# A change to a kernel

A Trainium2 kernel in raw Bass. Each change is traced through the code before it is run; then its result is given, and at the end why.

## The inputs

From the reference program:

~~~python
kernel_name = 'mk_decoder_preln_d1_seqx_r8_5c9738'
~~~

The reference program's inputs, by name, type and shape:

~~~text
x: float32 [4, 512, 128]
ctx_1024: float32 [4, 77, 128]
L0_attn_Wu: float32 [256, 128]
L0_attn_bu: float32 [256]
L0_attn_Wv: float32 [256, 128]
L0_attn_bv: float32 [256]
L0_attn_Wo: float32 [128, 256]
L0_attn_bo: float32 [128]
L0_attn_zero: float32 [8, 1]
L0_attn_pos: float32 [8, 255]
L0_xattn_Wq: float32 [128, 16, 64]
L0_xattn_Wk: float32 [128, 16, 64]
L0_xattn_Wv: float32 [128, 16, 64]
L0_xattn_Wo: float32 [16, 64, 128]
L0_xattn_proj: float32 [128, 64]
L0_ffn_router_w: float32 [8, 128]
L0_ffn_w_gate: float32 [8, 256, 128]
L0_ffn_w_up: float32 [8, 256, 128]
L0_ffn_w_down: float32 [8, 128, 256]
~~~

## The kernel

This version passes the check below. Parts that the changes do not touch are left out, as marked.

~~~python
import concourse.bass as bass
from concourse import mybir
from contextlib import ExitStack
F32 = mybir.dt.float32
F32R = mybir.dt.float32r
BF16 = mybir.dt.bfloat16
I32 = mybir.dt.int32
U32 = mybir.dt.uint32
ALU = mybir.AluOpType
ACT = mybir.ActivationFunctionType
AX = mybir.AxisListType
P = 128
NB = 4
POS = 512
TPB = POS // P
TILES = NB * TPB
D1 = 256
MH, MHD = 8, 32
CTX = 77
H, DH, M = 16, 64, 128
HA = P + 2
G = 4
NG = H // G
UNITS = H // 2
LAG = 3
E, HID = 8, 256
TOKENS = NB * POS
TOPK = 2
CAP = TOKENS
ROW = P + 2
PAD_ROW = E * CAP
BLOCKS = 40
RING = 8
EBITS = 3
LN_EPS = 1e-5
RMS_EPS = 1e-8
RELU_EPS = 1e-3
RATIO = float(M) ** -0.5
NO_DEST = TOPK * TOKENS
def decoder_kernel(nc, x, ctxT, wuv, bu, bv, woaT, bo, coef, wkv, wqo, projT, router, wgu, wd,
                   out, xs, ys):
    with ExitStack() as ctx:
        def sb(name, shape, dt=F32, stack=ctx):
            return stack.enter_context(nc.sbuf_tensor(name, shape, dt))
        def sem(name):
            return ctx.enter_context(nc.semaphore(name))
        X = sb("X", [P, TILES, P])
        y2T_hi = sb("y2T_hi", [P, NB, POS], F32R)
        y2T_lo = sb("y2T_lo", [P, NB, POS], F32R)
        feat_hi = sb("feat_hi", [P, H * M], F32R)
        feat_lo = sb("feat_lo", [P, H * M], F32R)
        kvw_hi = sb("kvw_hi", [P, NB, H * HA], F32R)
        kvw_lo = sb("kvw_lo", [P, NB, H * HA], F32R)
        router_sb = sb("router_sb", [P, E])
        outT = sb("outT", [P, POS])
        y2 = sb("y2", [P, TPB, P])
        ident = sb("ident", [P, P])
        stats = sb("stats", [P, TILES, 6])
        moments = sb("moments", [P, TILES, 2])
        moments_b = sb("moments_b", [P, TPB, 2])
        rstd = sb("rstd", [P, TPB])
        var_eps = sb("var_eps", [P, TPB])
        p_mhalf = sb("p_mhalf", [P, TILES])
        iota_e = sb("iota_e", [P, E])
        tri = sb("tri", [P, E, E])
        before = sb("before", [P, P], BF16)
        ones_bf = sb("ones_bf", [P, P], BF16)
        dest = sb("dest", [P, NB, TOPK, TPB], I32)
        seq = sb("seq", [1, BLOCKS])
        pad_row = sb("pad_row", [P, ROW])
        base = sb("base", [P, E])
        table = sb("table", [1, BLOCKS], I32)
        word_of = sb("word_of", [1, BLOCKS // RING], I32)
        shifts = sb("shifts", [1, BLOCKS // RING, RING])
        with ExitStack() as first:
            def sa(name, shape, dt=F32):
                return sb(name, shape, dt, first)
            projT_sb = sa("projT_sb", [DH, M])
            wkv_sb = sa("wkv_sb", [P, H, P])
            wqo_sb = sa("wqo_sb", [P, H, P])
            wvo_hi = sa("wvo_hi", [P, H * P], F32R)
            wvo_lo = sa("wvo_lo", [P, H * P], F32R)
            ctxT_sb = sa("ctxT_sb", [P, NB * CTX])
            ctxT_hi = sa("ctxT_hi", [P, NB * CTX], F32R)
            ctxT_lo = sa("ctxT_lo", [P, NB * CTX], F32R)
            kp = sa("kp", [CTX, 2, G * M])
            vw = sa("vw", [CTX, 2, G, HA])
            wuv_hi = sa("wuv_hi", [P, 2 * D1], F32R)
            wuv_lo = sa("wuv_lo", [P, 2 * D1], F32R)
            woa_sb = sa("woa_sb", [P, 2, P])
            woa_hi = sa("woa_hi", [P, 2, P], F32R)
            woa_lo = sa("woa_lo", [P, 2, P], F32R)
            bias_v = sa("bias_v", [P, 2])
            bias_u = sa("bias_u", [P, 2])
            bias_o = sa("bias_o", [P, 1])
            coef_sb = sa("coef_sb", [P, 2, NB])
            xn = sa("xn", [P, TPB, P])
            xnT_hi = sa("xnT_hi", [P, POS], F32R)
            xnT_lo = sa("xnT_lo", [P, POS], F32R)
            v_hist = sa("v_hist", [P, NB, 2, POS])
            u_sb = sa("u_sb", [P, 2, POS])
            acc = sa("acc", [P, 2, 2, POS])
            wuv_sb = acc[:, 1, 0, :]
            o_hi = sa("o_hi", [P, 2, POS], F32R)
            o_lo = sa("o_lo", [P, 2, POS], F32R)
            ln1 = sa("ln1", [P, 9, TILES])
            p_half = sa("p_half", [P, TILES])
            p_mone = sa("p_mone", [P, TILES])
        V_EPS, RSTD, STD, RMS, INV, SCALE, ONE_RSTD, NEG_SHIFT, SHIFT = range(9)
        wgu_hi = sb("wgu_hi", [P, E, 2 * HID], F32R)
        wgu_lo = sb("wgu_lo", [P, E, 2 * HID], F32R)
        wd_hi = sb("wd_hi", [P, E, HID], F32R)
        wd_lo = sb("wd_lo", [P, E, HID], F32R)
        with ExitStack() as second:
            def sc(name, shape, dt=F32):
                return sb(name, shape, dt, second)
            relu_z = sc("relu_z", [P, 2, POS])
            q = sc("q", [P, 2, POS])
            q_hi = sc("q_hi", [P, 4, POS], F32R)
            q_lo = sc("q_lo", [P, 4, POS], F32R)
            rden = sc("rden", [P, 2, TPB])
            wgu_raw = sc("wgu_raw", [P, 2, 2 * HID])
            wd_raw = sc("wd_raw", [P, 2, HID])
            rows = sc("rows", [P, TOPK, TPB, ROW])
            y3T = sc("y3T", [P, POS])
            l_max = sc("l_max", [P, TPB])
            l_sub = sc("l_sub", [P, TPB, E])
            l_exp = sc("l_exp", [P, TPB, E])
            l_sum = sc("l_sum", [P, TPB])
            prob = sc("prob", [P, TPB, E])
            top_v = sc("top_v", [P, TPB, 8])
            top_i = sc("top_i", [P, TPB, 8], U32)
            top_f = sc("top_f", [P, TPB, TOPK])
            chosen = sc("chosen", [P, TPB, TOPK, E])
            taken = sc("taken", [P, TPB, E], BF16)
            w_sum = sc("w_sum", [P, TPB])
            slot_e = sc("slot_e", [P, TPB, E])
            slot_k = sc("slot_k", [P, TPB, TOPK, E])
            slot_f = sc("slot_f", [P, TPB, TOPK])
            slot_i = sc("slot_i", [P, TPB, TOPK], I32)
            t_cnt = sc("t_cnt", [1, E], I32)
            t_nb = sc("t_nb", [1, E])
            t_prod = sc("t_prod", [1, E, E])
            t_end = sc("t_end", [1, E])
            t_start = sc("t_start", [1, E])
            t_val = sc("t_val", [1, E])
            t_ge = sc("t_ge", [1, 2, BLOCKS, E])
            t_oh = sc("t_oh", [1, BLOCKS, E])
            t_mul = sc("t_mul", [1, 2, BLOCKS, E])
            t_sum = sc("t_sum", [1, 3, BLOCKS])
        xb = sb("xb", [P, RING, ROW])
        meta = sb("meta", [P, RING, 2], I32)
        xT_hi = sb("xT_hi", [P, RING, P], F32R)
        xT_lo = sb("xT_lo", [P, RING, P], F32R)
        silu_g = sb("silu_g", [P, 2, HID])
        hid = sb("hid", [P, 2, HID])
        hT_hi = sb("hT_hi", [P, 2, HID], F32R)
        hT_lo = sb("hT_lo", [P, 2, HID], F32R)
        yo = sb("yo", [P, RING, P])
        y_back = sb("y_back", [P, TOPK, NB, POS])
        bank = [ctx.enter_context(nc.psum_tensor(f"bank{i}", [P, POS], F32)) for i in range(2)]
        num = ctx.enter_context(nc.psum_tensor("num", [P, TPB, POS], F32))
        bank += [num[:, i, :] for i in range(4)]
        bank += [ctx.enter_context(nc.psum_tensor(f"bank{i}", [P, POS], F32)) for i in (6, 7)]
        bank = [b if i in (2, 3, 4, 5) else b[:, :] for i, b in enumerate(bank)]
        uv_bank, kv_bank, ks_bank, o_bank, t_bank = bank[0:2], bank[2:4], bank[4:6], bank[6], bank[7]
        fold_bank = uv_bank + ks_bank
        z_bank = bank[0:2]
        ld_x = [sem(f"ld_x{n}") for n in range(NB)]
        ld_proj, ld_wqo, ld_ctx, ld_wuv = map(sem, ("ld_proj", "ld_wqo", "ld_ctx", "ld_wuv"))
        ld_wkv = [sem(f"ld_wkv{g}") for g in range(NG)]
        ld_small, ld_woa = map(sem, ("ld_small", "ld_woa"))
# ... lines 173 to 190 left out
        t_full, t_free = sem("t_full"), sem("t_free")
        conv_step, o_prod, o_hi_done, o_lo_done = sem("conv_step"), sem("o_prod"), sem("o_hi_done"), sem("o_lo_done")
        o_full, outT_done = sem("o_full"), sem("outT_done")
        ln2_stats, ln2_moments, ln2_step, y2_done, y2T_hi_done = map(sem, ("ln2_stats", "ln2_moments", "ln2_step", "y2_done", "y2T_hi_done"))
        z_full, relu_done, q_done, q_hi_done, q_lo_done, q_lo_late = map(
            sem, ("z_full", "relu_done", "q_done", "q_hi_done", "q_lo_done", "q_lo_late"))
        num_done, rden_done, att_done = sem("num_done"), sem("rden_done"), sem("att_done")
        tb_full = sem("tb_full")
        ln3_stats, ln3_moments, ln3_step, y3_done, y3T_done, y3_twice = map(
            sem, ("ln3_stats", "ln3_moments", "ln3_step", "y3_done", "y3T_done", "y3_twice"))
        logits_full, exp_done, rank_full = sem("logits_full"), sem("exp_done"), sem("rank_full")
        route = sem("route")
        dest_done, sent = sem("dest_done"), sem("sent")
        moe_hi_done, moe_split = sem("moe_hi_done"), sem("moe_split")
        table_step = sem("table_step")
        ld_xb = [sem(f"ld_xb{j}") for j in range(RING)]
        meta_done, tx_full, xT_hi_done, xT_lo_done = map(sem, ("meta_done", "tx_full", "xT_hi_done", "xT_lo_done"))
        gu_full, silu_done, hid_done = sem("gu_full"), sem("silu_done"), sem("hid_done")
        th_full, hT_hi_done, hT_lo_done = sem("th_full"), sem("hT_hi_done"), sem("hT_lo_done")
        dn_full, yo_done = sem("dn_full"), sem("yo_done")
        y_sent = [sem(f"y_sent{j}") for j in range(RING)]
        ld_y = [sem(f"ld_y{n}") for n in range(NB)]
        add_step = sem("add_step")
        stored = sem("stored")
        block = ctx.enter_context(nc.Block())
        def t_job(kind, n):
            order = [("xn", 0)]
            for m in range(1, NB):
                order += [("xn", m), ("out", m - 1), ("y2", m - 1)]
            order += [("out", NB - 1), ("y2", NB - 1)]
            return order.index((kind, n))
        def split_matmul(ps, a_hi, a_lo, b_hi, b_lo, start=True, stop=True):
            nc.tensor.matmul(ps, a_hi, b_hi, start=start, stop=False)
            nc.tensor.matmul(ps, a_hi, b_lo, start=False, stop=False)
            return nc.tensor.matmul(ps, a_lo, b_hi, start=False, stop=stop)
        def batch(t, n):
            return t[:, n, :] if isinstance(n, int) else t[:, bass.ds(n, 1), :].rearrange("p a c -> p (a c)")
        def tile_of(n, t):
            return X[:, TPB * n + t, :] if isinstance(n, int) else \
                X[:, bass.ds(n * TPB + t, 1), :].rearrange("p a c -> p (a c)")
        xs_blocks = xs.rearrange("(a p) c -> p a c", p=P)
        x_view = x.rearrange("n (t p) d -> n p t d", p=P)
        out_view = out.rearrange("n (t p) d -> n p t d", p=P)
        ys_view = ys.rearrange("(k n t p) d -> k n p t d", k=TOPK, n=NB, p=P)
        FILL_ROWS = xs_blocks.shape[1]
        CONSTS = 16 + RING
        PE_OUT, PE_Y2, ACT_Y2, DVE_Y2, POOL_LN2 = 1, 5, 5, 2, 2
        POOL_NORM = 3
        SCATTER = (13, 13, 14, 15)
        LATE_LO = (13, 14, 15)
        EARLY_LO = H - len(LATE_LO)
        DVE_NORM = 1
        DVE_ROUTE = (3, 4, 5, 5, 6, 6, 7, 7, 9, 9)
        ACT_Y3 = 6
        ACT_EXP = 8
        PE_Y3, PE_LOGITS, PE_RANKS = 6, 7, 12
        ROUTE_STEPS = 24
        TAKEN_STEP = 16
        FILLS = 3 * 16
        TABLE_STEPS = 17
        LN1_STEPS = 10
        tx_bank, gu_bank, th_bank, dn_bank = bank[6:8], bank[0:2], bank[2:4], bank[4:6]
        def wait_past(eng, semaphore, value):
            if not isinstance(value, int) or value > 0:
                eng.wait_ge(semaphore, value)
        def wait_lo(eng, n, h):
            if h < 0:
                n, h = n - 1, h + H
            if isinstance(n, int) and n < 0:
                return
            if h in LATE_LO:
                eng.wait_ge(q_lo_late, n * len(LATE_LO) + LATE_LO.index(h) + 1)
            else:
                eng.wait_ge(q_lo_done, n * EARLY_LO + h + 1)
        def over_batches(eng, body, end):
            body(0, None)
            with eng.Fori(1, NB) as n:
                body(n, n - 1)
            end()
        def wait_alone(eng, semaphore, value):
            eng.wait_ge(semaphore, value)
            if not isinstance(value, int):
                eng.sem_inc(waits_passed, 1)
        def pipeline(eng, stages, window=None):
            depth = max(lag for lag, _ in stages)
            def tick(i, j):
                for lag, fn in stages:
                    s = i * RING + (j - lag)
                    if not isinstance(s, int) or 0 <= s < BLOCKS:
                        fn(s, (j - lag) % RING, i + (j - lag) // RING, *((j - lag,) if window else ()))
            if window:
                window(0)
            for j in range(RING):
# ... lines 284 to 294 left out
        def _(sp):
# ... lines 296 to 299 left out
            sp.dma_start(wqo_sb[:, :, :], wqo).then_inc(ld_wqo, 16)
            sp.dma_start(wuv_sb, wuv).then_inc(ld_wuv, 16)
            for dst, src in ((bias_v[:, :], bv), (bias_u[:, :], bu), (bias_o[:, :], bo), (coef_sb[:, :, :], coef)):
                sp.dma_start(dst, src).then_inc(ld_small, 16)
            sp.dma_start(router_sb[:, :], router).then_inc(ld_small, 16)
# ... lines 305 to 319 left out
            def load_block(s, j, reused):
                row = sp.value_load(table[0:1, bass.ds(s, 1)], min_val=0, max_val=PAD_ROW)
                if reused:
                    sp.wait_ge(tx_full, s - RING + 1)
                    sp.wait_ge(meta_done, s - RING + 1)
                sp.dma_start(xb[:, j, :], xs[bass.ds(row, P), :]).then_inc(ld_xb[j], 16)
# ... lines 326 to 341 left out
        def _(pool):
            g = nc.gpsimd
            made = []
            def const(ins):
                ins.then_inc(consts, 1)
                made.append(ins)
# ... lines 348 to 396 left out
            def split(dst_hi, dst_lo, src, done, count):
                g.tensor_copy(dst_hi, src).then_inc(done, 1)
                pool.wait_ge(done, count + 1)
                g.tensor_tensor(dst_lo, src, dst_hi, ALU.subtract).then_inc(done, 1)
            pool.wait_ge(ld_woa, 16)
            split(woa_hi[:, :, :], woa_lo[:, :, :], woa_sb[:, :, :], woa_split, 0)
            def ln_rstd(var_ap, step_sem, count):
                g.tensor_scalar(var_eps[:, :], var_ap, LN_EPS, None, ALU.add).then_inc(step_sem, 1)
                pool.wait_ge(step_sem, count + 1)
                g.tensor_tensor(rstd[:, :], var_eps[:, :], p_mhalf[:, 0:TPB], ALU.pow).then_inc(step_sem, 1)
            def ln2(n):
                pool.wait_ge(ln2_moments, TPB * (n + 1))
                ln_rstd(moments_b[:, :, 1], ln2_step, 2 * n)
            for n in range(NB):
# ... lines 411 to 416 left out
                                    ALU.mult, ALU.add).then_inc(shortcut_done, 1)
                if n + 1 < NB:
                    pool.wait_ge(t_full, t_job("xn", n) + 1)
                    for t in range(TPB * (n + 1), TPB * (n + 2)):
                        g.tensor_scalar(xn[:, t % TPB, :], X[:, t, :], moments[:, t, 0:1], ln1[:, SCALE, t:t + 1],
                                        ALU.subtract, ALU.mult).then_inc(xn_done, 1)
                if n:
                    ln2(n - 1)
                pool.wait_ge(o_hi_done, n + 1)
                g.tensor_tensor(o_lo[:, :, :], acc[:, n % 2, :, :], o_hi[:, :, :], ALU.subtract).then_inc(o_lo_done, 1)
            pool.wait_ge(filled, FILLS)
            def third_norm(m):
                wait_alone(pool, ln3_moments, m * TPB + TPB)
                g.tensor_scalar(var_eps[:, :], moments_b[:, :, 1], LN_EPS, None, ALU.add).then_inc(ln3_step, 1)
                if not isinstance(m, int) or m > 0:
                    wait_alone(pool, sent, m * 16 * TOPK * TPB)
                pool.wait_ge(ln3_step, m * 2 + 1)
                g.tensor_tensor(rstd[:, :], var_eps[:, :], p_mhalf[:, 0:TPB], ALU.pow).then_inc(ln3_step, 1)
                g.tensor_copy(rows[:, :, :, P].bitcast(I32),
                              batch4(dest, m).rearrange("p a k t -> p (a k) t")).then_inc(dest_done, 1)
            def batch4(t, m):
                return t[:, m:m + 1, :, :] if isinstance(m, int) else t[:, bass.ds(m, 1), :, :]
            def scatter(m, t):
                if t == 0:
                    pool.wait_ge(dest_done, m + 1)
                    pool.sem_inc(waits_passed, 1)
                    wait_alone(pool, y3_twice, m + 1)
                    wait_alone(pool, route, m * ROUTE_STEPS + ROUTE_STEPS + 1)
                for k in range(TOPK):
                    g.indirect_dma_start(
                        out=xs, out_offset=bass.IndirectOffsetOnAxis(ap=slot_i[:, t, k:k + 1], axis=0),
                        in_=rows[:, k, t, :], in_offset=None).then_inc(sent, 16)
            def attention(n, m):
                for k in range(H):
                    if m is None and k == POOL_LN2:
                        ln2(NB - 1)
                    if m is not None and k == POOL_NORM:
                        third_norm(m)
                    for t in range(TPB):
                        if m is not None and k == SCATTER[t]:
                            scatter(m, t)
                    if k not in LATE_LO:
                        f = n * H + k
                        pool.wait_ge(q_hi_done, f + 1)
                        wait_past(pool, num_done, (f - 3) * TPB)
                        g.tensor_tensor(q_lo[:, k % 4, :], q[:, k % 2, :], q_hi[:, k % 4, :], ALU.subtract).then_inc(q_lo_done, 1)
                    if m is None and k % 2 == 0:
                        e = k // 2
                        pool.wait_ge(moe_hi_done, 2 * e + 2)
                        g.tensor_tensor(wgu_lo[:, e, :], wgu_raw[:, e % 2, :], wgu_hi[:, e, :], ALU.subtract).then_inc(moe_split, 1)
                        g.tensor_tensor(wd_lo[:, e, :], wd_raw[:, e % 2, :], wd_hi[:, e, :], ALU.subtract).then_inc(moe_split, 1)
            def last_routing():
                third_norm(NB - 1)
                for t in range(TPB):
                    scatter(NB - 1, t)
                pool.wait_ge(sent, NB * 16 * TOPK * TPB)
                pool.sem_inc(waits_passed, 1)
            over_batches(pool, attention, last_routing)
            def take_meta(s, j, turn):
                wait_alone(pool, ld_xb[j], turn * 16 + 16)
                if not isinstance(s, int):
                    wait_alone(pool, y_sent[j], turn * 16)
                g.tensor_copy(meta[:, j, :], xb[:, j, P:P + 2].bitcast(I32)).then_inc(meta_done, 1)
            def send(s, j, turn):
                wait_alone(pool, yo_done, s + 1)
                g.indirect_dma_start(
                    out=ys, out_offset=bass.IndirectOffsetOnAxis(ap=meta[:, j, 0:1], axis=0),
                    in_=yo[:, j, :], in_offset=None, bounds_check=NO_DEST - 1, oob_is_err=False).then_inc(y_sent[j], 16)
            pipeline(pool, [(0, take_meta), (3, send)])
        @block.scalar
        def _(act):
            a = nc.scalar
            for n in range(NB):
                act.dma_start(X[:, TPB * n:TPB * (n + 1), :], x_view[n, :, :, :]).then_inc(ld_x[n], 16)
            a.preload_act_table(ACT.Silu)
            def copy(dst, src, **kw):
                return a.activation(dst, src, ACT.Copy, **kw)
            for g in range(NG):
                act.wait_ge(wk_full, g + 1)
                copy(feat_hi[:, POS * g:POS * (g + 1)], fold_bank[g], scale=RATIO).then_inc(wk_hi_done, 1)
            act.wait_ge(ld_ctx, 16)
            copy(ctxT_hi[:, :], ctxT_sb[:, :]).then_inc(ctx_hi_done, 1)
            for g in range(NG):
                act.wait_ge(wvo_full, g + 1)
                copy(wvo_hi[:, POS * g:POS * (g + 1)], fold_bank[g]).then_inc(wvo_hi_done, 1)
            act.wait_ge(ld_wuv, 16)
            copy(wuv_hi[:, :], wuv_sb).then_inc(wuv_hi_done, 1)
            act.wait_ge(ld_small, 16 * 5)
            act.wait_ge(consts, CONSTS)
            def y2T_high(n):
                act.wait_ge(t_full, t_job("y2", n) + 1)
                copy(y2T_hi[:, n, :], t_bank).then_inc(y2T_hi_done, 1)
            def mixer_output(n):
                act.wait_ge(o_full, n + 1)
                if n:
                    act.wait_ge(t_full, t_job("out", n - 1) + 1)
                a.activation(outT[:, :], o_bank, ACT.Identity, bias=bias_o[:, 0:1]).then_inc(outT_done, 1)
            for n in range(NB):
                def values(i):
                    f = NG * n + i
                    act.wait_ge(vw_full, f + 1)
                    if f >= 2:
                        act.wait_ge(ks_full, 2 * (f - 1))
                    copy(vw[:, i % 2, :, 0:P], kv_bank[1][0:CTX, :].rearrange("p (h d) -> p h d", h=G)).then_inc(vw_done, 1)
                def kvw_high(u):
                    act.wait_ge(ks_full, UNITS * n + u + 1)
                    copy(kvw_hi[:, n, 2 * HA * u:2 * HA * (u + 1)], ks_bank[u % 2][:, 0:2 * HA]).then_inc(ks_hi_done, 1)
                values(0)
                act.wait_ge(t_full, t_job("xn", n) + 1)
                if n:
                    act.wait_ge(uv_full, 4 * n)
                copy(xnT_hi[:, :], t_bank).then_inc(xnT_hi_done, 1)
                values(1)
                for i in range(4):
                    act.wait_ge(uv_full, 4 * n + i + 1)
                    if n and i == 2:
                        act.wait_ge(o_prod, n)
                    dst, bias = (v_hist[:, n, i, :], bias_v) if i < 2 else (u_sb[:, i - 2, :], bias_u)
                    a.activation(dst, uv_bank[i % 2], ACT.Silu, bias=bias[:, i % 2:i % 2 + 1]).then_inc(uv_evac, 1)
                    if n and i == 0:
                        mixer_output(n - 1)
                kvw_high(0)
                kvw_high(1)
                values(2)
                kvw_high(2)
                kvw_high(3)
                values(3)
                kvw_high(4)
                kvw_high(5)
                kvw_high(6)
                kvw_high(7)
                if n:
                    y2T_high(n - 1)
                act.wait_ge(o_prod, n + 1)
                if n:
                    act.wait_ge(o_full, n)
                copy(o_hi[:, :, :], acc[:, n % 2, :, :]).then_inc(o_hi_done, 1)
            for g in range(NG):
                if g == 2:
                    mixer_output(NB - 1)
                act.wait_ge(wq_full, g + 1)
                copy(feat_hi[:, POS * g:POS * (g + 1)], uv_bank[g % 2],
                     scale=RATIO).then_inc(wq_hi_done, 1)
            a.preload_act_table(ACT.Exp)
            act.wait_ge(ks_free, UNITS * NB)
            act.wait_ge(wq_lo_done, NG)
            def q_high(f, slot):
                act.wait_ge(q_done, f + 1)
                wait_past(act, num_done, (f - 3) * TPB)
                copy(q_hi[:, slot % 4, :], q[:, slot % 2, :]).then_inc(q_hi_done, 1)
            def turned_rows(m):
                act.wait_ge(tb_full, m + 1)
                copy(y3T[:, :], t_bank).then_inc(y3T_done, 1)
            def second_rows(m):
                act.wait_ge(y3_done, m * TPB + TPB)
                copy(rows[:, 1, :, 0:P], rows[:, 0, :, 0:P]).then_inc(y3_twice, 1)
            def exponentials(m):
                act.wait_ge(route, m * ROUTE_STEPS + 3)
                a.activation(l_exp[:, :, :], l_sub[:, :, :], ACT.Exp).then_inc(exp_done, 1)
            def attention(n, m):
                for k in range(H):
                    f = n * H + k
                    act.wait_ge(z_full, f + 1)
                    wait_past(act, q_done, f - 1)
                    a.activation(relu_z[:, k % 2, :], z_bank[k % 2], ACT.Relu).then_inc(relu_done, 1)
                    if k or m is not None:
                        q_high(f - 1, (k - 1) % H)
                    wait_lo(act, n, k - 2)
                    act.wait_ge(relu_done, f + 1)
                    copy(q[:, k % 2, :], relu_z[:, k % 2, :], bias=RELU_EPS).then_inc(q_done, 1)
                    if m is None and k % 2 == 0:
                        e = k // 2
                        act.wait_ge(ld_moe[e % 2], 32 * (e // 2 + 1))
                        copy(wgu_hi[:, e, :], wgu_raw[:, e % 2, :]).then_inc(moe_hi_done, 1)
                        copy(wd_hi[:, e, :], wd_raw[:, e % 2, :]).then_inc(moe_hi_done, 1)
                    if m is None and k == ACT_Y2:
                        y2T_high(NB - 1)
                    if m is not None and k == ACT_Y3:
                        turned_rows(m)
                        second_rows(m)
                    if m is not None and k == ACT_EXP:
                        exponentials(m)
            def last_routing():
                q_high(NB * H - 1, H - 1)
                turned_rows(NB - 1)
                second_rows(NB - 1)
                exponentials(NB - 1)
            over_batches(act, attention, last_routing)
            a.preload_act_table(ACT.Silu)
            def x_high(s, j, turn):
                act.wait_ge(tx_full, s + 1)
                copy(xT_hi[:, j, :], tx_bank[j % 2][:, 0:P]).then_inc(xT_hi_done, 1)
            def gate(s, j, turn):
                act.wait_ge(gu_full, s + 1)
                a.activation(silu_g[:, j % 2, :], gu_bank[j % 2][:, 0:HID], ACT.Silu).then_inc(silu_done, 1)
            def h_high(s, j, turn):
                act.wait_ge(th_full, s + 1)
                copy(hT_hi[:, j % 2, :], th_bank[j % 2][:, 0:HID]).then_inc(hT_hi_done, 1)
            def weigh(s, j, turn):
                act.wait_ge(dn_full, s + 1)
                act.wait_ge(meta_done, s + 1)
                a.activation(yo[:, j, :], dn_bank[j % 2][:, 0:P], ACT.Copy,
                             scale=meta[:, j, 1:2].bitcast(F32)).then_inc(yo_done, 1)
            pipeline(act, [(0, x_high), (1, gate), (2, h_high), (3, weigh)])
        @block.vector
        def _(dve):
            v = nc.vector
            def lo(dst, src, hi, scale=1.0, op=ALU.mult):
                return v.scalar_tensor_tensor(dst, src, scale, hi, op, ALU.subtract)
            def first_moments(n):
                dve.wait_ge(ld_x[n], 16)
                for t in range(TPB * n, TPB * (n + 1)):
                    v.bn_stats(stats[:, t, :], X[:, t, :]).then_inc(stats_done, 1)
                dve.wait_ge(stats_done, TPB * (n + 1))
                for t in range(TPB * n, TPB * (n + 1)):
                    v.bn_aggr(moments[:, t, :], stats[:, t, :]).then_inc(moments_done, 1)
            def wk_low(g):
                dve.wait_ge(wk_hi_done, g + 1)
                part = slice(POS * g, POS * (g + 1))
                lo(feat_lo[:, part], fold_bank[g], feat_hi[:, part], RATIO).then_inc(wk_lo_done, 1)
            def wvo_low(g):
                dve.wait_ge(wvo_hi_done, g + 1)
                part = slice(POS * g, POS * (g + 1))
                lo(wvo_lo[:, part], fold_bank[g], wvo_hi[:, part]).then_inc(wvo_lo_done, 1)
# ... lines 641 to 654 left out
            dve.wait_ge(wuv_hi_done, 1)
            lo(wuv_lo[:, :], wuv_sb, wuv_hi[:, :]).then_inc(wuv_lo_done, 1)
            dve.wait_ge(ln1_step, LN1_STEPS + 2)
            for t in range(TPB):
# ... lines 659 to 661 left out
            def conv(ins):
                steps[0] += 1
                ins.then_inc(conv_step, 1)
# ... lines 665 to 675 left out
            def second_norm(n):
                dve.wait_ge(ln2_step, 2 * (n + 1))
                for t in range(TPB):
                    v.tensor_scalar(y2[:, t, :], X[:, TPB * n + t, :], moments_b[:, t, 0:1], rstd[:, t:t + 1],
                                    ALU.subtract, ALU.mult).then_inc(y2_done, 1)
            def y2T_low(n):
                dve.wait_ge(y2T_hi_done, n + 1)
                lo(y2T_lo[:, n, :], t_bank, y2T_hi[:, n, :]).then_inc(t_free, 1)
            for n in range(NB):
                def keys(i):
                    f = NG * n + i
                    dve.wait_ge(kp_full, f + 1)
                    if f >= 2:
                        dve.wait_ge(ks_full, 2 * (f - 1))
                    v.tensor_scalar(kp[:, i % 2, :], kv_bank[0][0:CTX, :], 0.0, RELU_EPS, ALU.max, ALU.add).then_inc(kp_done, 1)
                def kvw_low(u):
                    dve.wait_ge(ks_hi_done, UNITS * n + u + 1)
                    part = slice(2 * HA * u, 2 * HA * (u + 1))
                    lo(kvw_lo[:, n, part], ks_bank[u % 2][:, 0:2 * HA], kvw_hi[:, n, part]).then_inc(ks_free, 1)
                def convolve(m):
                    for j in range(2):
                        if m == n:
                            conv(v.tensor_scalar(acc[:, n % 2, j, :], v_hist[:, 0, j, :], coef_sb[:, j, m:m + 1], None, ALU.mult))
                        else:
                            dve.wait_ge(conv_step, steps[0] - 1)
                            conv(v.scalar_tensor_tensor(acc[:, n % 2, j, :], v_hist[:, n - m, j, :], coef_sb[:, j, m:m + 1],
                                                        acc[:, n % 2, j, :], ALU.mult, ALU.add))
                keys(0)
                dve.wait_ge(xnT_hi_done, n + 1)
# ... lines 705 to 731 left out
                dve.wait_ge(conv_step, steps[0])
                v.tensor_tensor(acc[:, n % 2, :, :], acc[:, n % 2, :, :], u_sb[:, :, :], ALU.mult).then_inc(o_prod, 1)
            def wq_low(g):
                dve.wait_ge(wq_hi_done, g + 1)
                part = slice(POS * g, POS * (g + 1))
                lo(feat_lo[:, part], uv_bank[g % 2], feat_hi[:, part], RATIO).then_inc(wq_lo_done, 1)
            for g in range(NG):
                wq_low(g)
            v.memset(l_max[:, :], 0.0).then_inc(route, 1)
            def over(ap, dim, shape):
                return ap.unsqueeze(dim).broadcast_to(shape)
# ... lines 743 to 745 left out
            def weighted_sum(n, h):
                f = n * H + h
                dve.wait_ge(num_done, f * TPB + TPB)
                banks = num[:, 2 * (h % 2):2 * (h % 2) + 2, 0:2 * HA].rearrange("p b (t c) -> p b t c", t=2)
                v.reciprocal(rden[:, h % 2, :].rearrange("p (b t) -> p b t", t=2), banks[:, :, :, P]).then_inc(rden_done, 1)
                wait_past(dve, att_done, f * TPB)
                dve.wait_ge(rden_done, f + 1)
                for t in range(TPB):
                    v.scalar_tensor_tensor(tile_of(n, t), banks[:, t // 2, t % 2, 0:P], rden[:, h % 2, t:t + 1], tile_of(n, t),
                                           ALU.mult, ALU.add).then_inc(att_done, 1)
            def third_moments(m):
                wait_alone(dve, att_done, m * H * TPB + H * TPB)
                for t in range(TPB):
                    v.bn_stats(stats[:, t, :], tile_of(m, t)).then_inc(ln3_stats, 1)
                wait_alone(dve, ln3_stats, m * TPB + TPB)
                for t in range(TPB):
                    v.bn_aggr(moments_b[:, t, :], stats[:, t, :]).then_inc(ln3_moments, 1)
            def third_norm(m):
                dve.wait_ge(ln3_step, m * 2 + 2)
                for t in range(TPB):
                    v.tensor_scalar(rows[:, 0, t, 0:P], tile_of(m, t), moments_b[:, t, 0:1], rstd[:, t:t + 1],
                                    ALU.subtract, ALU.mult).then_inc(y3_done, 1)
            def routing(m):
                count = [0]
                def step(make, wait=True):
                    if wait:
                        wait_alone(dve, route, m * ROUTE_STEPS + count[0] + 1)
                    count[0] += 1
                    make().then_inc(route, 1)
                kk, ke, e3 = [P, TPB, TOPK], [P, TPB, TOPK, E], [P, TPB, E]
                def softmax_start():
                    dve.wait_ge(logits_full, m + 1)
                    step(lambda: v.tensor_reduce(l_max[:, :], logits, AX.X, ALU.max), False)
                    step(lambda: v.tensor_tensor(l_sub[:, :, :], logits, over(l_max[:, :], 2, e3), ALU.subtract))
                def softmax_sum():
                    dve.wait_ge(exp_done, m + 1)
                    step(lambda: v.tensor_reduce(l_sum[:, :], l_exp[:, :, :], AX.X, ALU.add), False)
                    step(lambda: v.reciprocal(l_sum[:, :], l_sum[:, :]))
                def softmax_end():
                    step(lambda: v.tensor_tensor(prob[:, :, :], l_exp[:, :, :], over(l_sum[:, :], 2, e3), ALU.mult))
                def top():
                    for t in range(TPB):
                        step(lambda: v.max(top_v[:, t, :], prob[:, t, :]), t == 0)
                def top_index():
                    for t in range(TPB):
                        step(lambda: v.max_index(top_i[:, t, :], top_v[:, t, :], prob[:, t, :]), t == 0)
                def choose():
                    step(lambda: v.tensor_copy(top_f[:, :, :], top_i[:, :, 0:TOPK]))
                    step(lambda: v.tensor_tensor(chosen[:, :, :, :], over(top_f[:, :, :], 3, ke),
                                                 iota_e[:, :].unsqueeze(1).unsqueeze(1).broadcast_to(ke), ALU.is_equal))
                def take():
                    step(lambda: v.tensor_tensor(taken[:, :, :], chosen[:, :, 0, :], chosen[:, :, 1, :], ALU.add))
                    step(lambda: v.tensor_tensor(w_sum[:, :], top_v[:, :, 0], top_v[:, :, 1], ALU.add), False)
                def weights():
                    step(lambda: v.reciprocal(w_sum[:, :], w_sum[:, :]))
                    step(lambda: v.tensor_tensor(rows[:, :, :, P + 1].rearrange("p k t -> p t k"), top_v[:, :, 0:TOPK],
                                                 over(w_sum[:, :], 2, kk), ALU.mult))
                def slots():
                    dve.wait_ge(rank_full, m + 1)
                    step(lambda: v.tensor_tensor(slot_e[:, :, :], rank, over(base[:, :], 1, e3), ALU.add), False)
                    step(lambda: v.tensor_tensor(slot_k[:, :, :, :], chosen[:, :, :, :], over(slot_e[:, :, :], 2, ke), ALU.mult))
                def places():
                    step(lambda: v.tensor_reduce(slot_f[:, :, :], slot_k[:, :, :, :], AX.X, ALU.add))
                    step(lambda: v.tensor_tensor(base[:, :], base[:, :], total, ALU.add), False)
                    step(lambda: v.tensor_copy(slot_i[:, :, :], slot_f[:, :, :]))
                    assert count[0] == ROUTE_STEPS, count[0]
                return [softmax_start, softmax_sum, softmax_end, top, top_index, choose, take, weights, slots, places]
            def attention(n, m):
                if m is not None:
                    third_moments(m)
                    steps = list(zip(DVE_ROUTE, routing(m), strict=True))
                for k in range(H):
                    if k + 2 in LATE_LO:
                        low_part(n, k + 2)
                    if m is None and k == 0:
                        residual(NB - 1)
                    weighted_sum(n, k)
                    if m is None and k == 0:
                        second_norm(NB - 1)
                    if m is None and k == DVE_Y2:
                        y2T_low(NB - 1)
                    if m is not None:
                        if k == DVE_NORM:
                            third_norm(m)
# ... lines 830 to 832 left out
            def low_part(n, h):
                f = n * H + h
                dve.wait_ge(q_hi_done, f + 1)
                wait_past(dve, num_done, (f - 3) * TPB)
                v.tensor_tensor(q_lo[:, h % 4, :], q[:, h % 2, :], q_hi[:, h % 4, :], ALU.subtract).then_inc(q_lo_late, 1)
            def last_routing():
                third_moments(NB - 1)
                third_norm(NB - 1)
                for step in routing(NB - 1):
                    step()
            over_batches(dve, attention, last_routing)
            tcount = [0]
            def tstep(ins):
                tcount[0] += 1
                ins.then_inc(table_step, 1)
                dve.wait_ge(table_step, tcount[0])
# ... lines 849 to 882 left out
            def x_low(s, j, turn):
                dve.wait_ge(xT_hi_done, s + 1)
                lo(xT_lo[:, j, :], tx_bank[j % 2][:, 0:P], xT_hi[:, j, :]).then_inc(xT_lo_done, 1)
            def hidden(s, j, turn):
                dve.wait_ge(silu_done, s + 1)
                v.tensor_tensor(hid[:, j % 2, :], gu_bank[j % 2][:, HID:2 * HID], silu_g[:, j % 2, :], ALU.mult).then_inc(hid_done, 1)
            def h_low(s, j, turn):
                dve.wait_ge(hT_hi_done, s + 1)
                lo(hT_lo[:, j % 2, :], th_bank[j % 2][:, 0:HID], hT_hi[:, j % 2, :]).then_inc(hT_lo_done, 1)
# ... lines 892 to 900 left out
        def _(pe):
            def transposes(dst, srcs):
                for i, src in enumerate(srcs):
                    last = nc.tensor.transpose(dst[:, P * i:P * (i + 1)], src, ident[:, :])
                return last
            pe.wait_ge(ld_proj, 16)
            def project(ps, w, g):
                for h in range(G * g, G * (g + 1)):
                    last = nc.tensor.matmul(ps[:, M * (h % G):M * (h % G + 1)], w[0:DH, h, :], projT_sb[:, :],
                                            start=True, stop=True)
                return last
# ... lines 912 to 921 left out
            def turn(kind, n):
                if t_job(kind, n):
                    pe.wait_ge(t_free, t_job(kind, n))
            def out_back(n):
                pe.wait_ge(outT_done, n + 1)
                turn("out", n)
                transposes(t_bank, [outT[:, P * t:P * (t + 1)] for t in range(TPB)]).then_inc(t_full, 1)
            def mixer_out(n):
                pe.wait_ge(o_lo_done, n + 1)
                if n == 0:
                    pe.wait_ge(woa_split, 2)
                else:
                    pe.wait_ge(outT_done, n)
                for j in range(2):
                    last = split_matmul(o_bank, woa_hi[:, j, :], woa_lo[:, j, :], o_hi[:, j, :], o_lo[:, j, :],
                                        start=j == 0, stop=j == 1)
                last.then_inc(o_full, 1)
            def y2_back(n):
                pe.wait_ge(y2_done, TPB * (n + 1))
                turn("y2", n)
                transposes(t_bank, [y2[:, t, :] for t in range(TPB)]).then_inc(t_full, 1)
            for n in range(NB):
# ... lines 944 to 957 left out
                def kvw(u):
                    job = UNITS * n + u
                    if job >= 2:
                        pe.wait_ge(ks_free, job - 1)
                    pe.wait_ge(kp_done, NG * n + u // 2 + 1)
                    pe.wait_ge(vw_done, NG * n + u // 2 + 1)
                    for i in range(2):
                        h = 2 * (u % 2) + i
                        last = nc.tensor.matmul(ks_bank[u % 2][:, HA * i:HA * (i + 1)], kp[:, (u // 2) % 2, M * h:M * (h + 1)],
                                                vw[:, (u // 2) % 2, h, :], start=True, stop=True)
                    last.then_inc(ks_full, 1)
                if n == 0:
                    pe.wait_ge(ctx_lo_done, 1)
                context(0)
                if n == 0:
                    pe.wait_ge(consts, CONSTS)
                pe.wait_ge(xn_done, TPB * (n + 1))
                turn("xn", n)
                transposes(t_bank, [xn[:, t, :] for t in range(TPB)]).then_inc(t_full, 1)
                context(1)
                if n == 0:
                    pe.wait_ge(wuv_lo_done, 1)
                pe.wait_ge(t_free, t_job("xn", n) + 1)
                for i in range(4):
                    if 4 * n + i >= 2:
                        pe.wait_ge(uv_evac, 4 * n + i - 1)
                    w = slice(P * ((i + 2) % 4), P * ((i + 2) % 4 + 1))
                    split_matmul(uv_bank[i % 2], wuv_hi[:, w], wuv_lo[:, w], xnT_hi[:, :], xnT_lo[:, :]).then_inc(uv_full, 1)
                    if n and i == 0:
                        mixer_out(n - 1)
                if n:
                    out_back(n - 1)
                kvw(0)
                kvw(1)
                context(2)
                kvw(2)
                kvw(3)
                context(3)
                kvw(4)
                kvw(5)
                if n:
                    y2_back(n - 1)
                kvw(6)
                kvw(7)
            pe.wait_ge(uv_evac, 4 * NB)
            for g in range(NG):
                if g == 2:
                    mixer_out(NB - 1)
                if g >= 2:
                    pe.wait_ge(wq_lo_done, g - 1)
                project(uv_bank[g % 2], wqo_sb, g).then_inc(wq_full, 1)
            pe.wait_ge(wq_lo_done, NG)
            pe.wait_ge(ks_free, UNITS * NB)
            def features(n, h):
                wait_past(pe, relu_done, n * H + h - 1)
                part = slice(M * h, M * (h + 1))
                split_matmul(z_bank[h % 2], feat_hi[:, part], feat_lo[:, part], batch(y2T_hi, n), batch(y2T_lo, n)
                             ).then_inc(z_full, 1)
            def numerators(n, h):
                f = n * H + h
                wait_lo(pe, n, h)
                kh, kl = (batch(k[:, :, HA * h:HA * (h + 1)], n) for k in (kvw_hi, kvw_lo))
                for t in range(TPB):
                    part = slice(P * t, P * (t + 1))
                    if t % 2 == 0:
                        wait_past(pe, att_done, (f - 2) * TPB + t + 2)
                    split_matmul(num[:, 2 * (h % 2) + t // 2, HA * (t % 2):HA * (t % 2 + 1)], q_hi[:, h % 4, part], q_lo[:, h % 4, part], kh, kl).then_inc(num_done, 1)
            def turn_rows(m):
                pe.wait_ge(y3_done, m * TPB + TPB)
                transposes(t_bank, [rows[:, 0, t, 0:P] for t in range(TPB)]).then_inc(tb_full, 1)
            def router_logits(m):
                pe.wait_ge(y3T_done, m + 1)
                pe.wait_ge(route, m * ROUTE_STEPS + 1)
                for t in range(TPB):
                    last = nc.tensor.matmul(o_bank[:, E * t:E * (t + 1)], y3T[:, P * t:P * (t + 1)], router_sb[:, :],
                                            start=t == 0, stop=t == TPB - 1, skip_group_check=True)
                last.then_inc(logits_full, 1)
            def ranks(m):
                pe.wait_ge(route, m * ROUTE_STEPS + TAKEN_STEP + 1)
                nc.tensor.matmul(o_bank[:, 64:64 + TPB * E], before[:, :], taken[:, :, :].rearrange("p t e -> p (t e)"),
                                 start=True, stop=False, skip_group_check=True)
                for t in range(TPB):
                    if t + 1 < TPB:
                        nc.tensor.matmul(o_bank[:, 64 + E * (t + 1):64 + E * TPB].rearrange("p (a e) -> p a e", e=E), ones_bf[:, :],
                                         taken[:, t, :].unsqueeze(1).broadcast_to([P, TPB - 1 - t, E]),
                                         start=False, stop=False, skip_group_check=True)
                    last = nc.tensor.matmul(o_bank[:, 128:128 + E], ones_bf[:, :], taken[:, t, :],
                                            start=False, stop=t == TPB - 1, skip_group_check=True)
                last.then_inc(rank_full, 1)
            def attention(n, m):
                for k in range(H):
                    features(n, k)
                    if k >= LAG:
                        numerators(n, k - LAG)
                    elif m is not None:
                        numerators(m, k - LAG + H)
                    if m is None:
                        if k == PE_OUT:
                            out_back(NB - 1)
                        if k == PE_Y2:
                            y2_back(NB - 1)
                        if k == H - 1:
                            pe.wait_ge(t_free, 3 * NB)
                    else:
                        if k == PE_Y3:
                            turn_rows(m)
                        if k == PE_LOGITS:
                            router_logits(m)
                        if k == PE_RANKS:
                            ranks(m)
            def last_routing():
                for h in range(H - LAG, H):
                    numerators(NB - 1, h)
                turn_rows(NB - 1)
                router_logits(NB - 1)
                ranks(NB - 1)
            over_batches(pe, attention, last_routing)
            pe.wait_ge(table_step, TABLE_STEPS)
            pe.wait_ge(moe_split, 2 * E)
            def turn_x(s, j, turn, offset):
                pe.wait_ge(ld_xb[j], turn * 16 + 16)
                if not isinstance(s, int) or s >= 2:
                    pe.wait_ge(xT_lo_done, s - 1)
                nc.tensor.transpose(tx_bank[j % 2][:, 0:P], xb[:, j, 0:P], ident[:, :]).then_inc(tx_full, 1)
            def gate_up(s, j, turn, offset):
                e = expert(offset)
                pe.wait_ge(xT_lo_done, s + 1)
                if not isinstance(s, int) or s >= 2:
                    pe.wait_ge(hid_done, s - 1)
                split_matmul(gu_bank[j % 2], xT_hi[:, j, :], xT_lo[:, j, :], batch_r(wgu_hi, e), batch_r(wgu_lo, e)
                             ).then_inc(gu_full, 1)
            def turn_h(s, j, turn, offset):
                pe.wait_ge(hid_done, s + 1)
                if not isinstance(s, int) or s >= 2:
                    pe.wait_ge(hT_lo_done, s - 1)
                transposes(th_bank[j % 2], [hid[:, j % 2, P * c:P * (c + 1)] for c in range(2)]).then_inc(th_full, 1)
            def down(s, j, turn, offset):
                e = expert(offset)
                pe.wait_ge(hT_lo_done, s + 1)
                if not isinstance(s, int) or s >= 2:
                    pe.wait_ge(yo_done, s - 1)
                for c in range(2):
                    part = slice(P * c, P * (c + 1))
                    last = split_matmul(dn_bank[j % 2][:, 0:P], hT_hi[:, j % 2, part], hT_lo[:, j % 2, part],
# ... lines 1102 to 1106 left out
            def load_experts(i):
                words[:] = [pe.value_load(word_of[0:1, bass.ds(w, 1)]) if not isinstance(w, int) or 0 <= w < BLOCKS // RING
                            else None for w in (i - 1, i)]
            def expert(offset):
                word = words[0] if offset < 0 else words[1]
                return ((word >> (EBITS * (offset % RING))) & (E - 1)).with_bounds(min_val=0, max_val=E - 1)
            def batch_r(t, e):
                return t[:, bass.ds(e, 1), :].rearrange("p a c -> p (a c)")
            pipeline(pe, [(0, turn_x), (1, gate_up), (2, turn_h), (3, down)], load_experts)
def kernel(**inputs):
# ... lines 1117 to 1139 left out
    for name, a in arrays.items():
        feed["in_" + name] = np.ascontiguousarray(a)
        args.append(nc.dram_tensor("in_" + name, a.shape, F32, kind="ExternalInput").ap())
    out = nc.dram_tensor("out", (NB, POS, P), F32, kind="ExternalOutput").ap()
    dispatched = nc.dram_tensor("dispatched", (PAD_ROW + P, ROW), F32, kind="Internal").ap()
    expert_out = nc.dram_tensor("expert_out", (TOPK * TOKENS, P), F32, kind="Internal").ap()
# ... lines 1146 to 1149 left out
~~~

## The check

Each version is built for the chip and then run in the instruction-level simulator with its race detector on. The run must end, and the outputs must be finite and agree with the reference within bounds. A version can fail by a data race, a semaphore race, a deadlock, NaN or inf, wrong values, a read of memory that it has not written, or a refusal by the build. The simulator fills memory that was never written with NaN and refuses most reads of bytes that still belong to an earlier tile.

## Change 1, to the kernel above

~~~diff
--- before.py
+++ after.py
@@ -234,7 +234,8 @@
         ys_view = ys.rearrange("(k n t p) d -> k n p t d", k=TOPK, n=NB, p=P)
         FILL_ROWS = xs_blocks.shape[1]
         CONSTS = 16 + RING
-        PE_OUT, PE_Y2, ACT_Y2, DVE_Y2, POOL_LN2 = 1, 5, 5, 2, 2
+        PE_MIXER, PE_OUT, PE_Y2, ACT_Y2, DVE_Y2, POOL_LN2 = 1, 2, 6, 6, 3, 2
+        SPLIT = (3, 4, 6, 7, 9, 10, 12, 13)
         POOL_NORM = 3
         SCATTER = (13, 13, 14, 15)
         LATE_LO = (13, 14, 15)
@@ -460,8 +461,8 @@
                         pool.wait_ge(q_hi_done, f + 1)
                         wait_past(pool, num_done, (f - 3) * TPB)
                         g.tensor_tensor(q_lo[:, k % 4, :], q[:, k % 2, :], q_hi[:, k % 4, :], ALU.subtract).then_inc(q_lo_done, 1)
-                    if m is None and k % 2 == 0:
-                        e = k // 2
+                    if m is None and k in SPLIT:
+                        e = SPLIT.index(k)
                         pool.wait_ge(moe_hi_done, 2 * e + 2)
                         g.tensor_tensor(wgu_lo[:, e, :], wgu_raw[:, e % 2, :], wgu_hi[:, e, :], ALU.subtract).then_inc(moe_split, 1)
                         g.tensor_tensor(wd_lo[:, e, :], wd_raw[:, e % 2, :], wd_hi[:, e, :], ALU.subtract).then_inc(moe_split, 1)
@@ -552,8 +553,6 @@
                     act.wait_ge(o_full, n)
                 copy(o_hi[:, :, :], acc[:, n % 2, :, :]).then_inc(o_hi_done, 1)
             for g in range(NG):
-                if g == 2:
-                    mixer_output(NB - 1)
                 act.wait_ge(wq_full, g + 1)
                 copy(feat_hi[:, POS * g:POS * (g + 1)], uv_bank[g % 2],
                      scale=RATIO).then_inc(wq_hi_done, 1)
@@ -584,11 +583,13 @@
                     wait_lo(act, n, k - 2)
                     act.wait_ge(relu_done, f + 1)
                     copy(q[:, k % 2, :], relu_z[:, k % 2, :], bias=RELU_EPS).then_inc(q_done, 1)
-                    if m is None and k % 2 == 0:
-                        e = k // 2
+                    if m is None and k in SPLIT:
+                        e = SPLIT.index(k)
                         act.wait_ge(ld_moe[e % 2], 32 * (e // 2 + 1))
                         copy(wgu_hi[:, e, :], wgu_raw[:, e % 2, :]).then_inc(moe_hi_done, 1)
                         copy(wd_hi[:, e, :], wd_raw[:, e % 2, :]).then_inc(moe_hi_done, 1)
+                    if m is None and k == PE_MIXER:
+                        mixer_output(NB - 1)
                     if m is None and k == ACT_Y2:
                         y2T_high(NB - 1)
                     if m is not None and k == ACT_Y3:
@@ -1001,8 +1002,6 @@
                 kvw(7)
             pe.wait_ge(uv_evac, 4 * NB)
             for g in range(NG):
-                if g == 2:
-                    mixer_out(NB - 1)
                 if g >= 2:
                     pe.wait_ge(wq_lo_done, g - 1)
                 project(uv_bank[g % 2], wqo_sb, g).then_inc(wq_full, 1)
@@ -1052,6 +1051,8 @@
                     elif m is not None:
                         numerators(m, k - LAG + H)
                     if m is None:
+                        if k == PE_MIXER:
+                            mixer_out(NB - 1)
                         if k == PE_OUT:
                             out_back(NB - 1)
                         if k == PE_Y2:
~~~

### Trace

1. The hunks, in order.
   - Constants: `PE_MIXER = 1` is new. `PE_OUT` goes 1→2, `PE_Y2` and `ACT_Y2` 5→6, `DVE_Y2` 2→3. `POOL_LN2` stays 2. `SPLIT` lists eight ticks.
   - Pool: `wgu_lo`/`wd_lo` splits run at `k in SPLIT`, with `moe_hi_done` and `moe_split`.
   - Scalar, wq loop: `mixer_output(NB - 1)` at `g == 2` is removed. It touches o_bank (bank 6), `bias_o`, `outT`, `outT_done`.
   - Scalar, attention: the expert copies move to `SPLIT`, and `mixer_output(3)` runs at k=1.
   - PE, wq loop: `mixer_out(NB - 1)` at `g == 2` is removed. It reads `woa_hi`, `woa_lo`, `o_hi`, `o_lo`, writes bank 6, and waits on `o_lo_done` and `outT_done`.
   - PE, attention: `mixer_out(3)` runs at k=1 after `features(0, 1)`.

2. `SPLIT` counts. It has eight entries, so e runs 0..7 and both engines use the same list. Scalar increments `moe_hi_done` twice per e and Pool waits for `2 * e + 2`. The total of `moe_split` is still 16, which is what `pe.wait_ge(moe_split, 2 * E)` asks. The refill waits of `wgu_raw` on SP are left out and not guessed at.

3. Does the turn order of t_bank still hold? `t_job("out", 3)` is 10 and `t_job("y2", 3)` is 11. `out_back(3)` at k=2 waits `outT_done >= 4` and `t_free >= 10`; `y2_back(3)` at k=6 waits `y2_done >= 16` and `t_free >= 11`. Program order on PE keeps 10 before 11, so the numbering stands.

4. Is there a cycle of waits? PE: features(0,0), features(0,1), mixer_out(3). Scalar at k=1 needs `z_full >= 2`, then `o_full >= 4`, both already issued by PE. PE at k=2 needs `relu_done >= 1`, then `outT_done >= 4`, given by scalar's k=1. Vector's `residual(3)` at k=0 (body left out) can then get its transpose. PE at k=3 runs numerators(0,0) on `q_lo_done >= 1`, which Pool gives at k=0. Pool's k=2 `ln2(3)` waits `ln2_moments >= 16`, presumably produced by residual. Vector's `second_norm(3)` follows weighted_sum(0,0). PE at k=6 runs numerators(0,3), needing `att_done` 6 and 8, which weighted_sum(0,1) supplies; then y2_back. Vector's `y2T_low(3)` sits after weighted_sum(0,3) and waits for scalar's k=6 copy. Numerators(0,4) at k=7 need `att_done` 12 from weighted_sum(0,2), already passed. The printed lines show no cycle.

5. PSUM. `mixer_out(3)` writes bank 6. At that time features use banks 0 and 1 and numerators banks 2..5. `outT` is read by `out_back(3)` only after `outT_done >= 4`, and its previous reader `out_back(2)` is covered by `act.wait_ge(t_full, t_job("out", n - 1) + 1)`. These are clean.

6. The moved reads take SBUF operands from the `first` stack, which closes before `wgu_hi` and the `second` stack are allocated. Do the bytes of `woa_hi`/`woa_lo` still stand at tick 1? Offsets from the start of `first`, bytes per partition: projT 512, wkv 8192 (to 8704), wqo to 16896, wvo_hi to 25088, wvo_lo to 33280, three ctxT of 1232 to 36976, kp 4096 to 41072, vw 4160 to 45232, wuv_hi and wuv_lo to 49328, woa_sb to 50352, `woa_hi` 50352–51376, `woa_lo` 51376–52400, then bias_v, bias_u, `bias_o` near 52416.

7. After the close: wgu_hi 16384, wgu_lo to 32768, wd_hi to 40960, wd_lo to 49152. Next is `relu_z`, 2 × 2048: slot 0 at 49152–51200, slot 1 at 51200–53248. Slot 0 covers the first 848 bytes of `woa_hi`; slot 1 covers the rest of `woa_hi`, all of `woa_lo`, and `bias_o`. Alignment padding of a few bytes does not separate ranges this far into each other.

8. Could the allocator avoid reuse? Persistent tensors come to about 115 KB (kvw alone 66560, y2T and feat 16384 each, X 8192) and `first` to about 96 KB, together near 211 KB. The Trainium skill gives about 208 KiB usable per partition, so the 49152 bytes of expert weights and all of `second` cannot fit without reusing `first`. The placement in step 7 takes the freed range in order.

9. Who orders the relu writes against the mixer reads? Scalar at k=0: `act.wait_ge(z_full, f + 1)` with f=0, then `a.activation(relu_z[:, k % 2, :], ...)`. `z_full` 1 comes from features(0,0), issued before `mixer_out(3)`. The earlier scalar waits, `ks_free` 32 and `wq_lo_done` 4, also do not follow mixer_out. At k=1, `z_full >= 2` comes from features(0,1), again before mixer_out. So the writes of `relu_z[:, 0]` and `relu_z[:, 1]` have no order with PE's reads of `woa_hi` and `woa_lo`. Scalar also writes slot 1 at k=1 before its own `mixer_output(3)` reads `bias_o`, so the bias is overwritten by program order. The removed block had placed mixer_out before wq_full 3, hence before `wq_lo_done` 4 and every relu.

10. Another order removed with the block: the wait `o_lo_done >= 4` preceded wq_full 3, wq_hi and wq_low(2), hence vector's `v.memset(l_max...)`. By the same layout (q to 57344, q_hi to 65536, q_lo to 73728, rden, wgu_raw, wd_raw to 79904, rows to 84064, y3T to 86112), `l_max` is at 86112, inside acc slot 1 (83172–87268). Pool's `o_lo` for n=3 reads acc slot 1 and nothing printed orders it before that memset now. This is a second unordered pair.

11. Weighing. The waits show no deadlock, and banks and counts agree. The relu_z writes over `woa_hi`/`woa_lo` lack any semaphore on every schedule, and the acc/l_max pair lacks one too. On a chip wrong values would follow from the clobbered weights and bias, but in the check the race detector meets the unordered access first. The forecast is a data race in SBUF.

Verdict before the run: it fails with a data race (chance of passing: 4 in 100).

### Result

The version failed with a data race.

~~~text
RaceCondition: Single-core race (core 0)
WRITE(l_max) without proper synchronization with prior op READ(acc) which is Pool instruction #91, but this WRITE is only synchronized with Pool instructions through #90.
Prior Instruction I-563 :  PL TensorTensor wait:S[o_hi_done]>=4 out=[dt.float32r@o_lo_set:[[1024, 128], [1, 1024]]] in=[dt.float32@acc_set+1024:[[2048, 128], [1, 1024]], dt.float32r@o_hi_set:[[1024, 128], [1, 1024]]] op=AluOpType.subtract  update:S[o_lo_done]++1
Current Instruction I-2133 : DVE Memset out=[dt.float32@l_max_set:[[4, 128], [1, 4]]] mode=Const constant=0  update:S[route]++1
~~~

## Trying a fix

Step 10 already found the reported pair: Pool instruction #91, the `o_lo` subtract for n=3, reads `acc`, while the DVE memset of `l_max` is ordered only through #90. Step 9's `relu_z` writes over `woa_hi`, `woa_lo` and `bias_o` need placement beyond the bytes rewritten early; the memset needs `o_full` at NB.

~~~diff
--- before.py
+++ after.py
@@ -89,9 +89,6 @@
             wuv_lo = sa("wuv_lo", [P, 2 * D1], F32R)
             woa_sb = sa("woa_sb", [P, 2, P])
-            woa_hi = sa("woa_hi", [P, 2, P], F32R)
-            woa_lo = sa("woa_lo", [P, 2, P], F32R)
             bias_v = sa("bias_v", [P, 2])
             bias_u = sa("bias_u", [P, 2])
-            bias_o = sa("bias_o", [P, 1])
             coef_sb = sa("coef_sb", [P, 2, NB])
             xn = sa("xn", [P, TPB, P])
@@ -107,4 +104,7 @@
             p_half = sa("p_half", [P, TILES])
             p_mone = sa("p_mone", [P, TILES])
+            woa_hi = sa("woa_hi", [P, 2, P], F32R)
+            woa_lo = sa("woa_lo", [P, 2, P], F32R)
+            bias_o = sa("bias_o", [P, 1])
         V_EPS, RSTD, STD, RMS, INV, SCALE, ONE_RSTD, NEG_SHIFT, SHIFT = range(9)
         wgu_hi = sb("wgu_hi", [P, E, 2 * HID], F32R)
@@ -739,4 +739,5 @@
             for g in range(NG):
                 wq_low(g)
+            dve.wait_ge(o_full, NB)
             v.memset(l_max[:, :], 0.0).then_inc(route, 1)
             def over(ap, dim, shape):
~~~

The weights and `bias_o` move to about 94112–96164 in `first`, where only the late table tensors reach. The total stays the same. `o_hi` shifts to 85216–89312 and now covers `l_max`, so the wait is on `o_full`, which follows both the Pool read and the PE reads. PE needs nothing from DVE's attention before that increment, so no cycle appears. Left-out SP waits and table steps remain the risk; a pass is likely. Chance of passing: 84 in 100.

The patched version passed the check.

The passing run bears out the cause as a whole; no run tested the move or the wait alone, and the patched version was not run on a chip. The patch cures both overlaps. The Pool read alone needs `o_lo_done`; with `o_hi` shifted over `l_max`, PE's reads need `o_full` as well. It holds vector at the memset until that increment, while the change's ticks all stay. The printed lines show no other place to mend.

## Why change 1 failed

Bytes that one engine writes and another engine reads or writes need a semaphore order. The message shows that rule, and the Trainium skill's "Trainium Architecture — The Big Picture" calls unsynced concurrent access to the same memory a real hazard. Before the change, `mixer_out(NB - 1)` at `g == 2` carried that order to vector and to scalar's first relu.

A chip would be harmed (not run): by the declared layout, scalar's relu into slot 1 of `relu_z` overwrites `bias_o` before its own `mixer_output(NB - 1)` reads it, certain in program order. The reported pair itself is a timing hazard.

The trace in hindsight. The forecast was right. Step 10 names the reported pair, with offsets that recount correctly. Steps 6 to 9 put the `relu_z` fault first; that fault is separate, supported by the code, and not reported because the run stopped at the memset. By the printed lines the patched version has neither fault. Step 4 rested on the left-out `residual` body, and step 2 on the unseen refill waits in SP's lines; the passing run, which keeps the same ticks, settles both doubts for the simulator. The failing result confirms that `second` reuses the freed range, which step 8 had inferred from the space total.

To carry over. When a block with waits is moved later in a kernel whose buffers share bytes across closed stacks, list every read and write that it makes or had ordered, and check that each engine's first write of each later tensor laid over those bytes is still ordered after that access, across engines by a semaphore path. Moving a tensor shifts the ones behind it, so repeat the check on the new layout.
